# A change to a kernel

A Trainium2 kernel in raw Bass. Each change is traced through the code before it is run; then its result is given, and at the end why.

## The inputs

From the reference program:

~~~python
kernel_name = 'mk_gnn_preln_d2_gnn_r64_d3a5fb'
~~~

The reference program's inputs, by name, type and shape:

~~~text
x: float32 [100000, 128]
src: int32 [25000]
dst: int32 [25000]
edge_attr_32: float32 [25000, 32]
L0_gnn_epsilon: float32 [1]
L0_gnn_We: float32 [32, 128]
L0_gnn_be: float32 [128]
L0_gnn_W1: float32 [128, 128]
L0_gnn_b1: float32 [128]
L0_gnn_g1: float32 [128]
L0_gnn_beta1: float32 [128]
L0_gnn_W2: float32 [128, 128]
L0_gnn_b2: float32 [128]
L0_gnn_g2: float32 [128]
L0_gnn_beta2: float32 [128]
L1_gnn_W: float32 [128, 128]
L1_gnn_b: float32 [128]
~~~

## The kernel

This version passes the check below. Parts that the changes do not touch are left out, as marked.

~~~python
import concourse.bass as bass
from concourse import mybir
from contextlib import ExitStack
def preln_gin_then_gcn(nc, x, src, dst, edge_attr, epsilon, We, be, W1, b1, g1, beta1,
                       W2, b2, g2, beta2, Wl, bl, out):
    f32, f16, i32 = mybir.dt.float32, mybir.dt.float16, mybir.dt.int32
    ALU = mybir.AluOpType
    ACT = mybir.ActivationFunctionType
    N, D = x.shape
    E, DE = edge_attr.shape
    P = 128
    J = 4
    GE = P * J
    NG = 2 * -(-E // (2 * GE))
    NTILE = NG * J
    G1, G2 = 5, 8
# ... lines 17 to 19 left out
    C = 8
    BN = P * C
    NB = -(-N // BN)
    TAIL = N - BN
    SEEN = ((NB - 1) * BN - TAIL) // C
    CN = 2 * C
    NBIG = -(-N // (P * CN))
    SEEN_BIG = (NBIG * P * CN - N) // CN
    BANK = 512
    PAD = N + G2 * P
    ROWS = out.shape[0]
    EPS = 1e-5
    QB = 9
    QW = 1 << QB
    HALVES = -(-(PAD + 1) // (QW * P))
    B = 6
# ... lines 36 to 46 stand in the diff
    assert NB % B == 2 and NG == NBIG + 1 and (NBIG * P * CN - N) % CN == 0
    assert ROWS > PAD and (ROWS - N) % P == 0 and NG - 2 == GFULL and TREST > 0 and G1 <= G2
    assert ((NB - 1) * BN - TAIL) % C == 0 and TFULL // J == GFULL
    table = out
    dis_tab = nc.dram_tensor("inv_sqrt_degree", (HALVES * P * QW, 1), f32, kind="Internal").ap()
    y1_s = nc.dram_tensor("y1_feature_major", (NB, P, BN), f32, kind="Internal").ap()
    def wait(eng, sem, value):
        if not (isinstance(value, int) and value <= 0):
            eng.wait_ge(sem, value)
# ... lines 56 to 70 left out
    def node_rows(t, k, lo=0):
        base = TAIL if tail(k) else BN * k
        return t[bass.ds(base + lo * C, (P - lo) * C), :].rearrange("(p c) d -> p (c d)", c=C)
    def kept(t, k):
        return t[:, bass.ds(k, 1), :].rearrange("p a f -> p (a f)")
    def spilled(t, k):
        return t[bass.ds(k, 1), :, :].rearrange("a p f -> p (a f)")
    def flat(t):
        return t[:, :, :].rearrange("p a f -> p (a f)")
    ctx = ExitStack()
    with ctx:
        def sem(name):
            return ctx.enter_context(nc.semaphore(name))
        def sems(name, n):
            return [sem(f"{name}{m}") for m in range(n)]
        def spilt_sems(name):
            return {u: sem(f"{name}{u}") for u in SPILT}
# ... lines 88 to 94 left out
        src_i = sb("src_i", [P, NG, J], i32)
        dst_i = sb("dst_i", [P, NG, J], i32)
        src_k = sb("src_k", [P, NG, J])
        dst_k = sb("dst_k", [P, NG, J])
        norm = ring("norm", 2, [P, NG, J])
# ... lines 100 to 110 left out
        need = sb("need", [1, NG], i32)
        big = sb("big", [P, max(NG * J * D + 3 * HALVES * QW, NKEPT * BN)])
        FREE = max(3 * HALVES * QW, NKEPT * BN - NG * J * D)
        spare = big[:, 0:FREE]
        msgs = big[:, FREE:FREE + NG * J * D].rearrange("p (g f) -> p g f", g=NG)
        ykept = big[:, 0:NKEPT * BN].rearrange("p (n f) -> p n f", n=NKEPT)
        psum = [ctx.enter_context(nc.psum_tensor(f"psum{n}", [P, 2 * BANK], f32)) for n in range(4)]
        pool_go = sem("pool_go"); dve_go = sem("dve_go")
        top_max = sem("top_max"); top_turned = sem("top_turned"); top_row = sem("top_row")
        s_kin = sems("s_kin", 2); s_pad = sem("s_pad"); s_same = sem("s_same"); s_gap = sem("s_gap"); s_hop = sem("s_hop"); s_dest = sem("s_dest")
        s_tot = sem("s_tot"); s_pay = sem("s_pay"); s_sent = sems("s_sent", 2); s_landed = sem("s_landed")
        place_scope = ctx.enter_context(ExitStack())
        seen = sb("s_seen", [P, NTILE], f32, place_scope); gap = sb("s_gap_", [P, NTILE], f32, place_scope); hop = sb("s_hop_", [P, NTILE], f32, place_scope)
        dest = sb("s_dest_", [P, NTILE], i32, place_scope)
# ... lines 125 to 131 stand in the diff
            if g:
                pool.wait_ge(s_sent[(g - 1) % 2], 16 * G1 * ((g - 1) // 2 + 1))
                pool.sem_inc(s_landed, 1)
            pool.sem_inc(pool_go, 1)
            for j in range(G1):
                t = g * G1 + j
                pool.indirect_dma_start(
                    out=table[:, :], out_offset=bass.IndirectOffsetOnAxis(ap=dest[:, t:t + 1], axis=0),
                    in_=flat(msgs)[:, t * D:(t + 1) * D], in_offset=None, compute_op=ALU.add).then_inc(s_sent[g % 2], 16)
        def pairs(same, j, lo, hi):
            base = j * (j + 1) // 2
            return same[:, (base + lo) * P:(base + hi) * P]
        def tiles(t, g):
            return t[:, g * G1:(g + 1) * G1]
        def first_tiles(n):
            return flat(dst_k)[:, 0:n * G1].rearrange("p (g j) -> p g j", j=G1)
        def start_places(dve):
            dve.tensor_tensor(gap[:, :].rearrange("p (g j) -> p g j", j=G1),
                              trash[:, 0:G1].rearrange("p (a j) -> p a j", a=1).broadcast_to((P, NS, G1)),
                              first_tiles(NS), ALU.subtract).then_inc(s_gap, 1)
            dve.wait_ge(s_gap, 1)
        def compare(dve, g, same, keyT):
            dve.wait_ge(s_kin[g % 2], 16 * (g // 2 + 1))
            wait(dve, s_tot, g - len(same) + 1)
            if g == LASTS:
                dve.memset(keyT[g % 2][:, E - g * G1 * P:G1 * P], PAD).then_inc(s_pad, 1)
                dve.wait_ge(s_pad, 1)
            for j in range(G1):
                t = g * G1 + j
                dve.scalar_tensor_tensor(out=pairs(same[g % len(same)], j, 0, j + 1), in0=keyT[g % 2][:, 0:(j + 1) * P],
                                         scalar=flat(dst_k)[:, t:t + 1], in1=upto[:, (G2 - 1 - j) * P:G2 * P],
                                         op0=ALU.is_equal, op1=ALU.mult, accum_out=seen[:, t:t + 1]).then_inc(s_same, 1)
        def place(dve, g):
            dve.wait_ge(s_same, G1 * (g + 1))
            dve.scalar_tensor_tensor(out=tiles(hop, g), in0=tiles(seen, g), scalar=1.0, in1=tiles(gap, g),
                                     op0=ALU.not_equal, op1=ALU.mult).then_inc(s_hop, 1)
            dve.wait_ge(s_hop, g + 1)
            dve.tensor_tensor(tiles(dest, g), tiles(hop, g), tiles(flat(dst_k), g), ALU.add).then_inc(s_dest, 1)
        def sums(pe, g, same, tot, depth):
            pe.wait_ge(s_same, G1 * (g + 1))
            wait(pe, s_pay, g - depth + 1)
            for o in range(G1):
                for j in range(o, G1):
                    t = g * G1 + j
                    m = nc.tensor.matmul(tot[:, o * D:(o + 1) * D], pairs(same[g % len(same)], j, o, o + 1),
                                         flat(msgs)[:, t * D:(t + 1) * D], start=(j == o), stop=(j == G1 - 1))
            m.then_inc(s_tot, 1)
        def keep(act, g, tot):
            act.wait_ge(s_tot, g + 1)
            act.activation(flat(msgs)[:, g * G1 * D:(g + 1) * G1 * D], tot[:, 0:G1 * D], ACT.Copy,
                           scale=sign[:, 0:1]).then_inc(s_pay, 1)
        with ExitStack() as edge_scope:
# ... lines 184 to 186 left out
            RN = 4
# ... lines 188 to 199 left out
            params = sem("params"); indices = sem("indices"); cleared = sem("cleared"); const = sem("const")
            rows_f = sem("rows_f"); turned = sem("turned"); keys = sem("keys"); placed = sem("placed"); sized = sem("sized"); emptied = sem("emptied"); wl_turned = sem("wl_turned")
            N_PARAMS = 2 * J + 4 + 1 + 7
            TA = min(P, NTILE); TB = NTILE - TA
            with ExitStack() as scope:
# ... lines 205 to 213 left out
                with nc.Block() as block:
# ... lines 215 to 265 left out
                    def _(dve):
# ... lines 267 to 271 left out
                        for n, (k, i) in enumerate(((src_k, src_i), (dst_k, dst_i))):
                            dve.tensor_copy(flat(i), psum[n][:, 0:NTILE]).then_inc(placed, 1)
                            dve.tensor_copy(flat(k), psum[n][:, 0:NTILE]).then_inc(turned, 1)
# ... lines 275 to 278 left out
                        dve.tensor_scalar(eps1[:, 0:1], epst[:, :], 1.0, None, ALU.add).then_inc(sized, 1)
# ... lines 280 to 282 left out
                        dve.tensor_scalar(sign[:, 0:1], eps1[:, 1:2], -2.0, 1.0, ALU.mult, ALU.add).then_inc(sized, 1)
                        dve.wait_ge(sized, 6)
                        dve.tensor_scalar(gain[:, 0:CN], unit[:, :], eps1[:, 0:1], sign[:, 0:1], ALU.mult, ALU.mult).then_inc(sized, 1)
                        dve.tensor_scalar(w1[:, :], w1_raw[:, :], sign[:, 0:1], None, ALU.mult).then_inc(sized, 1)
# ... lines 287 to 298 left out
            n_st = sem("n_st"); n_ch = sem("n_ch"); n_ap = sem("n_ap"); n_mn = sem("n_mn"); n_mv = sem("n_mv"); n_sd = sem("n_sd"); n_iv = sem("n_iv")
            n_rs = sem("n_rs"); n_nm = sem("n_nm"); n_h = sem("n_h"); n_out = sems("n_out", RN); n_landed = sem("n_landed")
            g_ea = sems("g_ea", RN); g_xs = sems("g_xs", 2); g_h = sem("g_h"); g_msg = sem("g_msg")
            g_tp = sem("g_tp"); g_tc = sem("g_tc"); g_ef = sem("g_ef"); g_er = sem("g_er")
            with ExitStack() as scope:
# ... lines 304 to 316 left out
                same_e = ring("e_same", 2, [P, PAIRS * P], f32, scope); keyT_e = [sb("e_key", [P, G1 * P], i32, scope), spare[:, 3 * wide:3 * wide + G1 * P].bitcast(i32)]
                top = sb("e_top", [P, EARLY], f32, scope); peak = sb("e_peak", [EARLY, 1], f32, scope)
                row = ring("e_row_", 2, [1, EARLY], i32, scope); need_0 = sb("need_0", [1, EARLY], i32, scope)
                def has_block(k):
                    return 0 <= k < NBIG
                def from_col(k):
                    return 0 if has_block(k) else CN
                def edges_of(k):
# ... lines 325 to 331 stand in the diff
                        def load(k):
                            u = k % RN
                            if has_block(k) and k >= EARLY_BIG:
# ... lines 335 to 341 left out
                            if g is not None:
                                wait(sp, s_same, G1 * (g - 1))
# ... lines 344 to 357 left out
                        def store(k):
                            sp.wait_ge(n_h, 2 * (k + 1))
                            lo = SEEN_BIG if k == NBIG - 1 else 0
                            sp.dma_start(big_rows(table, k, lo), hb[k % 2][lo:P].rearrange("p c d -> p (c d)")).then_inc(n_out[k % RN], 16)
# ... lines 362 to 368 left out
                    def _(pool):
                        for g in range(NG):
                            wait(pool, g_xs[g % 2], 16 * J * (g // 2))
                            pool.sem_inc(pool_go, 1)
                            for j in range(J):
                                pool.indirect_dma_start(
                                    out=msgs[:, g, j * D:(j + 1) * D], out_offset=None, in_=x[:, :],
                                    in_offset=bass.IndirectOffsetOnAxis(ap=src_i[:, g, j:j + 1], axis=0)).then_inc(g_xs[g % 2], 16)
# ... lines 377 to 381 left out
                    def _(dve):
# ... lines 383 to 393 left out
                        def chains(k, m):
                            if k is not None:
                                u, lo = k % RN, from_col(k)
                                even, odd = st[u][:, lo:COLS, 0:3], st[u][:, lo:COLS, 3:6]
                                dve.wait_ge(n_st, COLS * k + COLS - lo)
                                dve.tensor_tensor(apart[:, lo:COLS], even[:, :, 1], odd[:, :, 1], ALU.subtract).then_inc(n_ap, 1)
                            if m is not None:
                                v, at = m % RN, from_col(m)
                                dve.wait_ge(n_sd, m + 1)
                                dve.reciprocal(iv[v][:, at:COLS], sd[v][:, at:COLS]).then_inc(n_iv, 1)
                            if k is not None:
                                dve.wait_ge(n_ap, k + 1)
                                dve.scalar_tensor_tensor(out=between[:, lo:COLS], in0=apart[:, lo:COLS], scalar=D / 4, in1=apart[:, lo:COLS],
                                                         op0=ALU.mult, op1=ALU.mult).then_inc(n_ch, 1)
                                dve.tensor_tensor(within[:, lo:COLS], even[:, :, 2], odd[:, :, 2], ALU.add).then_inc(n_ch, 1)
                            if m is not None:
                                dve.wait_ge(n_iv, m + 1)
                                dve.tensor_tensor(rs[v][:, at:COLS], gain[:, at:COLS], iv[v][:, at:COLS], ALU.mult).then_inc(n_rs, 1)
                            if k is not None:
                                dve.tensor_tensor(means[u][:, lo:COLS], even[:, :, 1], odd[:, :, 1], ALU.add).then_inc(n_mn, 1)
                                dve.wait_ge(n_ch, 2 * (k + 1))
                                dve.tensor_tensor(var[u][:, lo:COLS], between[:, lo:COLS], within[:, lo:COLS], ALU.add).then_inc(n_mv, 1)
                            if m is not None:
                                dve.wait_ge(n_rs, m + 1)
                                dve.wait_ge(n_mn, m + 1)
                                dve.scalar_tensor_tensor(out=nm[v][:, at:COLS], in0=means[v][:, at:COLS], scalar=-0.5, in1=rs[v][:, at:COLS],
                                                         op0=ALU.mult, op1=ALU.mult).then_inc(n_nm, 1)
                        def messages(g):
# ... lines 422 to 430 left out
                            dve.scalar_tensor_tensor(out=msgs[:, g, :], in0=flat(hs), scalar=0.0, in1=flat(ef[g % 2]),
                                                     op0=ALU.max, op1=ALU.add).then_inc(g_msg, 1)
                        def blocks_needed(step):
                            if step == 0:
                                dve.tensor_reduce(top[:, :], first_tiles(EARLY), mybir.AxisListType.X, ALU.max).then_inc(top_max, 1)
                            if step == 1:
                                dve.wait_ge(top_turned, 1)
                                dve.tensor_reduce(peak[:, :], psum[3][0:EARLY, 0:P], mybir.AxisListType.X, ALU.max).then_inc(top_max, 1)
                            if step == 2:
                                dve.wait_ge(top_turned, 2)
                                dve.tensor_copy(row[0][:, :], psum[3][0:1, BANK:BANK + EARLY]).then_inc(top_row, 1)
# ... lines 442 to 444 left out
                                dve.tensor_scalar(need_0[:, :], row[1][:, :], 1.0, float(NBIG), ALU.add, ALU.min).then_inc(top_row, 1)
# ... lines 446 to 463 left out
                    def _(act):
                        def root(k):
                            u, lo = k % RN, from_col(k)
                            act.wait_ge(n_mv, k + 1)
                            act.activation(sd[u][:, lo:COLS], var[u][:, lo:COLS], ACT.Sqrt, bias=lneps[:, 0:1], scale=1.0 / D).then_inc(n_sd, 1)
# ... lines 469 to 471 left out
                        def apply(k):
# ... lines 473 to 476 left out
                            for c in range(CN):
                                a = act.activation(hb[k % 2][:, c, :], xb[u][:, c, :], ACT.Relu, bias=nm[u][:, c:c + 1],
                                                   scale=rs[u][:, c:c + 1])
# ... lines 480 to 484 left out
                        def features(g):
                            act.wait_ge(g_ef, g + 1)
                            wait(act, g_msg, g - 1)
                            act.activation(flat(ef[g % 2]), ef_p[g % EP], ACT.Relu).then_inc(g_er, 1)
# ... lines 489 to 507 left out
                    def _(pe):
                        def features(g):
# ... lines 510 to 513 left out
                            nc.tensor.transpose(eaT_p[g % EP], flat(ea[u]), ident[:, :]).then_inc(g_tp, 1)
# ... lines 515 to 518 left out
                        for k in range(NG):
                            features(k)
                            if k == 1:
                                pe.wait_ge(top_max, 1)
                                nc.tensor.transpose(psum[3][0:EARLY, 0:P], top[:, :], ident[:, :]).then_inc(top_turned, 1)
                            if k == 2:
                                pe.wait_ge(top_max, 2)
                                nc.tensor.transpose(psum[3][0:1, BANK:BANK + EARLY], peak[:, :], ident[0:EARLY, 0:EARLY]).then_inc(top_turned, 1)
# ... lines 527 to 539 left out
        bn_chain = sem("bn_chain"); bn_root = sem("bn_root")
        def batch_norm(dve, n, mvt, tmp):
# ... lines 542 to 545 left out
            link(dve.bn_aggr(mvt[:, 0:2], flat(stat)), 1)
            dve.wait_ge(bn_root, n + 1)
            link(dve.reciprocal(tmp[:, 1:2], tmp[:, 0:1]), 2)
            link(dve.tensor_tensor(bn_s[:, n:n + 1], g, tmp[:, 1:2], ALU.mult), 3)
            link(dve.tensor_tensor(tmp[:, 2:3], mvt[:, 0:1], b, ALU.add), 4)
            link(dve.tensor_tensor(tmp[:, 3:4], b, tmp[:, 2:3], ALU.subtract), 5)
            link(dve.scalar_tensor_tensor(out=bn_t[:, n:n + 1], in0=tmp[:, 3:4], scalar=bn_s[:, n:n + 1], in1=beta,
                                          op0=ALU.mult, op1=ALU.add), 6)
        def bn_square_root(act, n, mvt, tmp):
            act.wait_ge(bn_chain, 6 * n + 1)
            act.activation(tmp[:, 0:1], mvt[:, 1:2], ACT.Sqrt, bias=lneps[:, 0:1]).then_inc(bn_root, 1)
        def kept_y(i, u):
# ... lines 558 to 571 stand in the diff
        rows = [rows_all[:, u * BN:(u + 1) * BN].rearrange("p (c d) -> p c d", c=C) for u in range(B)]
        ys = [work[:, n * BN:(n + 1) * BN] for n in range(len(SPILT))]
        feats, zb = ([work[:, (len(SPILT) + n) * BN:(len(SPILT) + n + 1) * BN] for n in range(m, m + 2)] for m in (0, 2))
        y1_in = spilt_sems("y1_in"); p3_xin = sems("p3_xin", DEEP)
        def load_y1(sp, sem, i, u):
            sp.dma_start(ys[SPILT.index(u)][:, :], spilled(y1_s, B * i + u)).then_inc(sem[u], 16)
        more_rows = [spare[:, n * BN:(n + 1) * BN].rearrange("p (c d) -> p c d", c=C) for n in range(DEEP - B)]
        def x2_rows(k):
            return rows[k % B] if k < WIDER else (rows + more_rows)[k % DEEP]
        def row_user_before(k):
            return k - B if k < WIDER + B else k - DEEP
        def load_x(sp, k):
            sp.dma_start(x2_rows(k).rearrange("p c d -> p (c d)"), node_rows(x, k)).then_inc(p3_xin[k % DEEP], 16)
# ... lines 585 to 591 stand in the diff
        with ExitStack() as scope:
            mvt = sb("mvt1", [P, 2], f32, scope); tmp = sb("tmp1", [P, 4], f32, scope)
            size = PAIRS * P
            SAME = 3
            RW = HALVES * P
            assert SAME * size <= (len(SPILT) + 2) * BN and HALVES == 2 and QW == BANK
            same = [work[:, v * size:(v + 1) * size] for v in range(SAME)]
            used = {"rows": 0, "work": SAME * size}
            def scratch(n, dt=f32, home="rows"):
                lo = used[home]
                used[home] = lo + n
                whole = {"rows": rows_all, "work": work}[home]
                assert used[home] <= whole.shape[1]
# ... lines 605 to 617 stand in the diff
            tot_p = [psum[0], psum[1]]
            def kept_slot(k):
                return len(KEPT) * (k // B) + KEPT.index(k % B)
# ... lines 621 to 640 stand in the diff
                        u = k % B
                        if in_sbuf(u):
                            return
                        sp.wait_ge(p1_ev, k + 1)
                        sp.dma_start(spilled(y1_s, k), ys[SPILT.index(u)][:, :]).then_inc(p1_out[u], 16)
                    for k in range(NB):
                        wait(sp, p1_tp, k - B + 1)
                        sp.wait_ge(s_landed, sp.value_load(need_1[0:1, k:k + 1], min_val=1, max_val=NS))
                        sp.dma_start(rows[k % B].rearrange("p c d -> p (c d)"), node_rows(table, k)).then_inc(p1_in[k % B], 16)
                        if k >= LAG:
                            store(k - LAG)
                    for k in range(NB - LAG, NB):
                        store(k)
# ... lines 654 to 658 left out
                def _(pool):
                    pool.iota(iota_i, pattern=[[1, QW]], base=0, channel_multiplier=0).then_inc(a_iota, 1)
                    pool.iota(number_i, pattern=[[1, 1]], base=1, channel_multiplier=1).then_inc(w_iota, 1)
                    pool.iota(ends_i, pattern=[[BN, NB]], base=BN, channel_multiplier=0).then_inc(w_iota, 1)
                    pool.wait_ge(a_iota, 1)
                    pool.tensor_copy(iota_f, iota_i).then_inc(a_iota, 1)
                    pool.wait_ge(w_iota, 2)
                    pool.tensor_copy(number, number_i).then_inc(w_iota, 1)
                    pool.tensor_copy(ends, ends_i).then_inc(w_iota, 1)
                    for g in range(EARLY, NS):
                        if g > FILL:
                            if g == FILL + 1:
                                pool.wait_ge(dis_ready, 16 * HALVES)
                            gather_degrees(pool, EACH * (g - FILL - 1), EACH * (g - FILL))
                        scatter(pool, g)
                    pool.wait_ge(s_sent[(NS - 1) % 2], 16 * G1 * ((NS - 1) // 2 + 1))
                    pool.sem_inc(s_landed, 1)
                    gather_degrees(pool, EACH * (NS - FILL - 1), DEG_1)
                @block.vector
                def _(dve):
                    def split_keys():
                        dve.tensor_copy(key_i, flat(src_k)).then_inc(a_half, 1)
                        dve.wait_ge(a_half, 1)
                        dve.tensor_scalar(half_i[0], key_i, QB, None, ALU.logical_shift_right).then_inc(a_half, 1)
# ... lines 683 to 725 stand in the diff
                    dve.wait_ge(p1_bn, NB)
                    batch_norm(dve, 0, mvt, tmp)
                @block.tensor
                def _(pe):
# ... lines 730 to 739 stand in the diff
                        wait(pe, p1_hT, k - 1)
                        for c in range(C):
                            m = nc.tensor.transpose(psum[k % 2][:, c * P:(c + 1) * P], rows[k % B][:, c, :], ident[:, :])
# ... lines 743 to 756 stand in the diff
                    pe.wait_ge(w_step, 4)
                    pe.wait_ge(a_dis, 2)
                    turn(0)
# ... lines 760 to 769 left out
                def _(act):
                    def keep_y(k):
                        u = k % B
                        act.wait_ge(p1_y, k + 1)
                        if in_sbuf(u):
                            last_tile = ((kept_slot(k) + 1) * BN - FREE - 1) // D
                            if last_tile >= 0:
                                act.wait_ge(s_landed, min(last_tile, NTILE - 1) // G1 + 1)
                        else:
# ... lines 779 to 788 stand in the diff
                        act.activation(feats[k % 2], psum[k % 2][:, :], ACT.Copy).then_inc(p1_hT, 1)
                        if k:
                            keep_y(k - 1)
                    keep_y(NB - 1)
                    bn_square_root(act, 0, mvt, tmp)
        p2_z = sem("p2_z"); p2_y = sem("p2_y"); p2_bn = sem("p2_bn")
        with ExitStack() as scope:
            mvt = sb("mvt2", [P, 2], f32, scope); tmp = sb("tmp2", [P, 4], f32, scope)
            top = sb("b_top", [P, NG], f32, scope); peak = sb("b_peak", [NG, 1], f32, scope); row = ring("b_row_", 2, [1, NG], i32, scope)
            with nc.Block() as block:
# ... lines 799 to 812 left out
                def _(pool):
                    gather_degrees(pool, DEG_1, DEG_2)
                @block.scalar
                def _(act):
                    def relu(i, u):
# ... lines 818 to 824 left out
                        act.activation(feats[u % 2][:, :], y, ACT.Relu, bias=bn_t[:, 0:1], scale=bn_s[:, 0:1]).then_inc(p2_z, 1)
# ... lines 826 to 843 left out
                def _(dve):
# ... lines 845 to 848 left out
                    def blocks_needed():
# ... lines 850 to 855 left out
                        dve.tensor_scalar(row[1][:, :], row[0][:, :], BN.bit_length() - 1, None, ALU.logical_shift_right).then_inc(top_row, 1)
                        dve.wait_ge(top_row, 5)
                        dve.tensor_scalar(need[:, :], row[1][:, :], 1.0, float(NB), ALU.add, ALU.min).then_inc(top_row, 1)
# ... lines 859 to 862 left out
        p3_z1 = sem("p3_z1"); p3_y = sem("p3_y"); p3_z = sem("p3_z")
        p3_zb = sem("p3_zb"); p3_tp = sem("p3_tp"); p3_x2 = sem("p3_x2"); p3_out = sems("p3_out", DEEP)
        p3_landed = sem("p3_landed"); m_xs = sems("m_xs", 2)
        m_x2 = sem("m_x2"); m_st = sem("m_st"); m_mv = sem("m_mv"); m_sd = sem("m_sd")
        m_rs = sem("m_rs"); m_nm = sem("m_nm"); m_h = sem("m_h"); m_tp = sem("m_tp"); m_hT = sem("m_hT"); m_w = sem("m_w"); m_msg = sem("m_msg")
        m_norm = sem("m_norm"); t_same_ = sem("t_same_")
        t_hop = sem("t_hop"); t_dest = sem("t_dest"); t_tot = sem("t_tot"); t_pay = sem("t_pay"); t_sent = sems("t_sent", 2)
        with ExitStack() as scope:
            place_at = [0]
            def later(n):
                lo = place_at[0]
                place_at[0] = lo + n
                assert place_at[0] <= work.shape[1]
                return work[:, lo:lo + n]
# ... lines 877 to 879 left out
            hT = [later(GE) for v in range(RH)]
            st = ring("m_st_", R, [P, J, 6], f32, scope); mv = ring("m_mv_", R, [P, J, 2], f32, scope); sd = ring("m_sd_", R, [P, J], f32, scope)
            rs = ring("m_rs_", R, [P, J], f32, scope); nm = ring("m_nm_", R, [P, J], f32, scope)
# ... lines 883 to 888 stand in the diff
            size = G2 * (G2 + 1) // 2 * P
            same = [later(size), spare[:, 0:size], rows_all[:, 0:size]]
            keyT = [spare[:, n * BN:n * BN + G2 * P].bitcast(i32) for n in (DEEP - B, DEEP - B - 1)]
            assert size <= (DEEP - B - 1) * BN and G2 * P <= BN and FREE >= (DEEP - B + 1) * BN
            assert NM * G2 == NTILE and LASTM == NM - 1 and G2 % J == 0
            def pairs(v, j, lo, hi):
                base = j * (j + 1) // 2
                return same[v][:, (base + lo) * P:(base + hi) * P]
            def tiles(t, g):
                return t[:, g * G2:(g + 1) * G2]
            with nc.Block() as block:
                @block.sync
                def _(sp):
# ... lines 902 to 911 left out
                    def store(k):
                        sp.wait_ge(p3_x2, k + 1)
                        lo = SEEN if tail(k) else 0
                        sp.dma_start(node_rows(out, k, lo), x2_rows(k)[lo:P].rearrange("p c d -> p (c d)")).then_inc(p3_out[k % DEEP], 16)
# ... lines 916 to 936 left out
                    for k in range(seen_landed, NB):
                        landed(k)
                    for g in range(1, NM):
# ... lines 940 to 946 stand in the diff
                        pool.wait_ge(p3_landed, pool.value_load(need[0:1, g:g + 1], min_val=1, max_val=NB))
                        wait(pool, m_xs[g % 2], 16 * J * (g // 2))
                        pool.sem_inc(pool_go, 1)
                        for j in range(J):
                            pool.indirect_dma_start(
                                out=msgs[:, g, j * D:(j + 1) * D], out_offset=None, in_=out[:, :],
                                in_offset=bass.IndirectOffsetOnAxis(ap=dst_i[:, g, j:j + 1], axis=0)).then_inc(m_xs[g % 2], 16)
                    for v in range(2):
                        pool.wait_ge(m_xs[v], 16 * J * NG // 2)
                    for g in range(NM):
# ... lines 957 to 962 stand in the diff
                            pool.indirect_dma_start(
                                out=out[:, :], out_offset=bass.IndirectOffsetOnAxis(ap=dest[:, g * G2 + j:g * G2 + j + 1], axis=0),
                                in_=flat(msgs)[:, (g * G2 + j) * D:(g * G2 + j + 1) * D], in_offset=None, compute_op=ALU.add).then_inc(t_sent[g % 2], 16)
# ... lines 966 to 968 left out
                def _(dve):
                    def bias(k):
                        dve.wait_ge(p3_z, k + 1)
                        dve.tensor_scalar(zb[k % 2][:, :], zb[k % 2][:, :], cols[:, 6:7], None, ALU.add).then_inc(p3_zb, 1)
                    bias(0)
                    for k in range(NB):
                        if k + 1 < NB:
                            bias(k + 1)
# ... lines 977 to 979 left out
                        dve.tensor_tensor(r, psum[2 + k % 2][:, :], r, ALU.add).then_inc(p3_x2, 1)
                    def stats(k):
# ... lines 982 to 984 left out
                        dve.tensor_tensor(x2[u][:, :, :], msgs[:, k, :].rearrange("p (j d) -> p j d", j=J),
                                          blB[:, :].rearrange("p (a d) -> p a d", a=1).broadcast_to((P, J, D)), ALU.subtract).then_inc(m_x2, 1)
# ... lines 987 to 994 left out
                    def invert(k):
                        u = k % R
                        dve.wait_ge(m_sd, k + 1)
                        dve.reciprocal(rs[u][:, :], sd[u][:, :]).then_inc(m_rs, 1)
                        dve.wait_ge(m_rs, k + 1)
                        dve.scalar_tensor_tensor(out=nm[u][:, :], in0=mv[u][:, :, 0], scalar=-1.0, in1=rs[u][:, :],
# ... lines 1001 to 1006 stand in the diff
                                          ALU.mult).then_inc(m_msg, 1)
                    def compare(g):
                        v = g % len(same)
                        dve.wait_ge(s_kin[g % 2], 16 * (NS // 2 + g // 2 + 1))
# ... lines 1011 to 1017 left out
                        for j in range(G2):
                            t = g * G2 + j
                            dve.scalar_tensor_tensor(out=pairs(v, j, 0, j + 1), in0=keyT[g % 2][:, 0:(j + 1) * P], scalar=flat(src_k)[:, t:t + 1],
                                                     in1=upto[:, (G2 - 1 - j) * P:G2 * P], op0=ALU.is_equal, op1=ALU.mult,
                                                     accum_out=seen[:, t:t + 1]).then_inc(t_same_, 1)
                    def place(g):
                        dve.wait_ge(t_same_, G2 * (g + 1))
                        dve.scalar_tensor_tensor(out=tiles(hop, g), in0=tiles(seen, g), scalar=1.0, in1=tiles(gap, g),
# ... lines 1026 to 1033 stand in the diff
                    dve.wait_ge(m_norm, 1)
                    dve.wait_ge(s_gap, 2)
                    stats(0)
                    stats(1)
# ... lines 1038 to 1052 left out
                def _(act):
                    def relu1(i, u):
# ... lines 1055 to 1061 left out
                        act.activation(feats[u % 2][:, :], y, ACT.Relu, bias=bn_t[:, 0:1], scale=bn_s[:, 0:1]).then_inc(p3_z1, 1)
                    def step(i, u):
# ... lines 1064 to 1068 left out
                        act.activation(zb[u % 2][:, :], psum[u % 2][:, :], ACT.Relu, bias=bn_t[:, 1:2], scale=bn_s[:, 1:2]).then_inc(p3_z, 1)
                    relu1(0, 0)
                    steps(act, NB, B, step, 2)
                    def root(k):
                        act.wait_ge(m_mv, k + 1)
                        act.activation(sd[k % R][:, :], mv[k % R][:, :, 1], ACT.Sqrt, bias=lneps[:, 0:1]).then_inc(m_sd, 1)
                    def relu(k):
# ... lines 1076 to 1078 left out
                        for j in range(J):
                            a = act.activation(hs[w][:, j, :], x2[u][:, j, :], ACT.Relu, bias=nm[u][:, j:j + 1],
                                               scale=rs[u][:, j:j + 1])
                        a.then_inc(m_h, 1)
                    def keep(g):
                        act.wait_ge(t_tot, g + 1)
                        act.activation(flat(msgs)[:, g * G2 * D:(g + 1) * G2 * D], tot_p[:, :], ACT.Copy).then_inc(t_pay, 1)
# ... lines 1086 to 1168 left out
~~~

## The check

Each version is built for the chip and then run in the instruction-level simulator with its race detector on. The run must end, and the outputs must be finite and agree with the reference within bounds. A version can fail by a data race, a semaphore race, a deadlock, NaN or inf, wrong values, a read of memory that it has not written, or a refusal by the build. The simulator fills memory that was never written with NaN and refuses most reads of bytes that still belong to an earlier tile.

## Change 1, to the kernel above

~~~diff
--- before.py
+++ after.py
@@ -36,11 +36,12 @@
     KEPT = (2, 5)
     SPILT = [u for u in range(B) if u not in KEPT]
     NKEPT = NB // B * len(KEPT)
-    EARLY, FIRST_AT, SPACING = 12, 10, 3
-    FILL = 23
-    EACH = 5
-    DEG_1 = 170
-    DEG_2 = 330
+    EARLY, PLACED, FIRST_AT, SPACING = 8, 12, 10, 3
+    CHUNKS = 3
+    EACH = 2
+    DEG_1 = 96
+    DEG_2 = 256
+    LATE_TILES = 40
     LAG = 4
     DEEP, WIDER = 12, 24
     R, RH = 3, 2
@@ -125,7 +126,7 @@
         NS = NTILE // G1
         LASTS = E // (P * G1)
         PAIRS = G1 * (G1 + 1) // 2
-        assert NS * G1 == NTILE and LASTS == NS - 1 and NS <= P and NB <= P and EARLY < LASTS
+        assert NS * G1 == NTILE and LASTS == NS - 1 and NS <= P and NB <= P and EARLY <= PLACED < LASTS
         def scatter(pool, g):
             pool.wait_ge(s_pay, g + 1)
             pool.wait_ge(s_dest, g + 1)
@@ -325,7 +326,7 @@
                     return msgs[:, k, :].rearrange("p (j d) -> p j d", j=J)
                 def early_at(k):
                     g, rest = divmod(k - FIRST_AT, SPACING)
-                    return g if rest == 0 and 0 <= g < EARLY else None
+                    return g if rest == 0 and 0 <= g < PLACED else None
                 with nc.Block() as block:
                     @block.sync
                     def _(sp):
@@ -558,14 +559,15 @@
             return kept(ykept, len(KEPT) * i + KEPT.index(u))
         def in_sbuf(u):
             return u in KEPT
-        d_got = sem("d_got"); dis_ready = sem("dis_ready")
+        d_got = sem("d_got"); d_late = sem("d_late"); dis_ready = sem("dis_ready")
         def gather_degrees(pool, lo, hi):
             for q in range(lo, hi):
                 n, t = divmod(q, NTILE)
-                ends = (src_i, dst_i)[n]
+                ends = (dst_i, src_i)[n]
                 pool.indirect_dma_start(
                     out=flat(norm[n])[:, t:t + 1], out_offset=None, in_=dis_tab[:, :],
-                    in_offset=bass.IndirectOffsetOnAxis(ap=flat(ends)[:, t:t + 1], axis=0)).then_inc(d_got, 16)
+                    in_offset=bass.IndirectOffsetOnAxis(ap=flat(ends)[:, t:t + 1], axis=0)).then_inc(
+                        d_got if q < 2 * NTILE - LATE_TILES else d_late, 16)
         pass_scope = ExitStack()
         rows_all = sb("rows", [P, B * BN], f32, pass_scope)
         work = sb("work", [P, (len(SPILT) + 4) * BN], f32, pass_scope)
@@ -585,7 +587,7 @@
         def in_first_turn(i):
             return isinstance(i, int) and i == 0
         w_min = sem("w_min"); w_turned = sem("w_turned"); w_step = sem("w_step"); w_iota = sem("w_iota")
-        a_hot = sem("a_hot"); a_used = sem("a_used"); a_deg = sem("a_deg"); a_rt = sem("a_rt")
+        a_hot = sem("a_hot"); a_step = sem("a_step"); a_used = sem("a_used"); a_deg = sem("a_deg"); a_rt = sem("a_rt")
         a_dis = sem("a_dis"); a_iota = sem("a_iota"); a_half = sem("a_half")
         p1_in = sems("p1_in", B); p1_tp = sem("p1_tp"); p1_hT = sem("p1_hT"); p1_y = sem("p1_y"); p1_bn = sem("p1_bn")
         p1_ev = sem("p1_ev"); p1_out = spilt_sems("p1_out")
@@ -605,13 +607,15 @@
                 t = whole[:, lo:lo + n]
                 return t if dt == f32 else t.bitcast(dt)
             keyT = [scratch(G1 * P, i32) for v in range(2)]
-            hot_r = [scratch(RW // 2, f16) for j in range(G1)]
-            hot_c = [scratch(QW // 2, f16) for j in range(G1)]
+            twice = rows_all[:, used["rows"]:used["rows"] + HALVES * QW]
+            hot_r = [scratch(RW // 2, f16) for j in range(2 * G1)]
+            step_c = [scratch(QW // 2, f16) for j in range(2 * G1)]
             iota_i, iota_f = scratch(QW, i32), scratch(QW // 2, f16)
-            key_i, half_i, half_f = scratch(NTILE, i32), [scratch(NTILE, i32) for v in range(2)], [scratch(NTILE) for v in range(2)]
-            inv = scratch(HALVES * QW)
             least = scratch(NS, home="work"); floor = scratch(1, home="work"); number_i = scratch(1, i32, "work"); number = scratch(1, home="work")
             ends_i, ends = scratch(NB, i32, "work"), scratch(NB, home="work")
+            key_i, half_i = scratch(NTILE, i32, "work"), [scratch(NTILE, i32, "work") for v in range(2)]
+            half_f = [scratch(NTILE, home="work") for v in range(2)]
+            inv = scratch(HALVES * QW, home="work")
             before = scratch(NB, home="work"); latest = scratch(1, home="work")
             need_1 = sb("need_1", [1, NB], i32, scope)
             deg_p = psum[3][:, :]
@@ -621,20 +625,26 @@
             def y1_home(k):
                 return ykept[:, kept_slot(k), :] if in_sbuf(k % B) else ys[SPILT.index(k % B)]
             def counted(g):
-                done = (g - EARLY) * NS // (NS - EARLY)
-                return range(done, (g + 1 - EARLY) * NS // (NS - EARLY))
+                done = CHUNKS * (g - PLACED)
+                return range(min(done, NS), min(done + CHUNKS, NS))
+            COUNTED = PLACED + -(-NS // CHUNKS)
+            FILL = COUNTED - 4
+            assert COUNTED + 2 < NS
             with nc.Block() as block:
                 @block.sync
                 def _(sp):
-                    for g in range(EARLY, NS):
+                    def degrees():
+                        sp.wait_ge(a_dis, 2)
+                        for h in range(HALVES):
+                            sp.dma_start(dis_tab[h * P * QW:(h + 1) * P * QW, :].rearrange("(p q) a -> p (q a)", q=QW),
+                                         inv[:, h * QW:(h + 1) * QW]).then_inc(dis_ready, 16)
+                    for g in range(PLACED, NS):
+                        if g == COUNTED + 2:
+                            degrees()
                         n = E - LASTS * G1 * P if g == LASTS else G1 * P
                         wait(sp, s_same, G1 * (g - 1))
                         sp.dma_start(keyT[g % 2][:, 0:n], dst[G1 * P * g:G1 * P * g + n].rearrange(
                             "(a e) -> a e", a=1).broadcast_to((P, n))).then_inc(s_kin[g % 2], 16)
-                    sp.wait_ge(a_dis, 2)
-                    for h in range(HALVES):
-                        sp.dma_start(dis_tab[h * P * QW:(h + 1) * P * QW, :].rearrange("(p q) a -> p (q a)", q=QW),
-                                     inv[:, h * QW:(h + 1) * QW]).then_inc(dis_ready, 16)
                     sp.wait_ge(dis_ready, 16 * HALVES)
                     sp.wait_ge(w_step, 4)
                     def store(k):
@@ -683,43 +693,52 @@
                         dve.tensor_scalar(half_i[1], key_i, QW - 1, None, ALU.bitwise_and).then_inc(a_half, 1)
                         dve.wait_ge(a_half, 3)
                         dve.tensor_copy(half_f[0], half_i[0]).then_inc(a_half, 1)
-                        dve.tensor_copy(half_f[1], half_i[1]).then_inc(a_half, 1)
+                        dve.tensor_scalar(half_f[1], half_i[1], 0.5, None, ALU.add).then_inc(a_half, 1)
                         dve.wait_ge(a_half, 5)
                         dve.wait_ge(a_iota, 2)
                     def one_hots(g):
-                        wait(dve, a_used, G1 * g)
+                        wait(dve, a_used, G1 * (g - 1))
                         for j in range(G1):
                             t = G1 * g + j
-                            dve.tensor_scalar(hot_r[j], iota_f[:, 0:RW], half_f[0][:, t:t + 1], None, ALU.is_equal).then_inc(a_hot, 1)
-                            dve.tensor_scalar(hot_c[j], iota_f, half_f[1][:, t:t + 1], None, ALU.is_equal).then_inc(a_hot, 1)
+                            dve.tensor_scalar(hot_r[t % (2 * G1)], iota_f[:, 0:RW], half_f[0][:, t:t + 1], None, ALU.is_equal).then_inc(a_hot, 1)
+                    def inverse_roots():
+                        dve.wait_ge(a_used, NTILE)
+                        for h in range(HALVES):
+                            lo, hi = h * QW, (h + 1) * QW
+                            dve.tensor_copy(inv[:, lo:hi], deg_p[:, lo:hi]).then_inc(a_deg, 1)
+                            dve.wait_ge(a_deg, 3 * h + 1)
+                            dve.tensor_tensor(twice[:, lo:hi - 1], inv[:, lo:hi - 1], inv[:, lo + 1:hi], ALU.subtract).then_inc(a_deg, 1)
+                            dve.tensor_tensor(twice[:, hi - 1:hi], inv[:, hi - 1:hi], inv[:, lo:lo + 1], ALU.add).then_inc(a_deg, 1)
+                        dve.wait_ge(a_deg, 3 * HALVES)
+                        dve.tensor_scalar(inv, twice, 0.5, 1.0, ALU.mult, ALU.max).then_inc(a_deg, 1)
+                        dve.wait_ge(a_rt, 1)
+                        dve.reciprocal(inv, inv).then_inc(a_dis, 1)
+                        dve.wait_ge(a_dis, 1)
+                        dve.scalar_tensor_tensor(out=inv, in0=twice, scalar=0.0, in1=inv, op0=ALU.is_gt, op1=ALU.mult).then_inc(a_dis, 1)
                     dve.tensor_reduce(least, flat(dst_k).rearrange("p (g j) -> p g j", j=G1), mybir.AxisListType.X, ALU.min).then_inc(w_min, 1)
-                    for g in range(EARLY, NS):
+                    for g in range(PLACED, NS):
                         compare(dve, g, same, keyT)
                         place(dve, g)
-                        if g == EARLY:
+                        if g == PLACED:
                             split_keys()
                         for n in counted(g):
                             one_hots(n)
-                        if g == EARLY:
+                        if g == COUNTED:
+                            inverse_roots()
+                        if g == PLACED:
                             dve.wait_ge(w_turned, 1)
                             dve.tensor_reduce(floor[0:NS], psum[2][0:NS, 0:P], mybir.AxisListType.X, ALU.min).then_inc(w_min, 1)
                             dve.wait_ge(w_min, 2)
                             dve.wait_ge(w_iota, 4)
                             dve.tensor_scalar(before[0:NS], ends[0:NS], floor[0:NS], number[0:NS], ALU.is_gt, ALU.mult).then_inc(w_step, 1)
-                        if g == EARLY + 1:
+                        if g == PLACED + 1:
                             dve.wait_ge(w_turned, 2)
                             dve.tensor_reduce(latest[0:NB], psum[2][0:NB, P:P + NS], mybir.AxisListType.X, ALU.max).then_inc(w_step, 1)
-                        if g == EARLY + 2:
+                        if g == PLACED + 2:
                             dve.wait_ge(w_turned, 3)
                             dve.tensor_scalar(need_1[:, :], psum[2][0:1, BANK:BANK + NB], 1.0, None, ALU.max).then_inc(w_step, 1)
                             dve.wait_ge(w_step, 3)
                             dve.memset(need_1[:, NB - 1:NB], NS).then_inc(w_step, 1)
-                    dve.wait_ge(a_used, NTILE)
-                    dve.tensor_scalar(inv, deg_p, 1.0, None, ALU.max).then_inc(a_deg, 1)
-                    dve.wait_ge(a_rt, 1)
-                    dve.reciprocal(inv, inv).then_inc(a_dis, 1)
-                    dve.wait_ge(a_dis, 1)
-                    dve.scalar_tensor_tensor(out=inv, in0=deg_p, scalar=0.0, in1=inv, op0=ALU.is_gt, op1=ALU.mult).then_inc(a_dis, 1)
                     for k in range(NB):
                         dve.wait_ge(p1_ev, k + 1)
                         take_stats(dve, k, y1_home(k)).then_inc(p1_bn, 1)
@@ -730,10 +749,11 @@
                     def counts(g):
                         for j in range(G1):
                             t = G1 * g + j
-                            pe.wait_ge(a_hot, 2 * (t + 1))
+                            pe.wait_ge(a_hot, t + 1)
+                            pe.wait_ge(a_step, t + 1)
                             for h in range(HALVES):
-                                m = nc.tensor.matmul(deg_p[:, h * QW:(h + 1) * QW], hot_r[j][:, h * P:(h + 1) * P],
-                                                     hot_c[j], start=(t == 0), stop=(t == NTILE - 1))
+                                m = nc.tensor.matmul(deg_p[:, h * QW:(h + 1) * QW], hot_r[t % (2 * G1)][:, h * P:(h + 1) * P],
+                                                     step_c[t % (2 * G1)], start=(t == 0), stop=(t == NTILE - 1))
                             m.then_inc(a_used, 1)
                     def turn(k):
                         pe.wait_ge(p1_in[k % B], 16 * (k // B + 1))
@@ -743,14 +763,14 @@
                         m.then_inc(p1_tp, 1)
                     pe.wait_ge(w_min, 1)
                     nc.tensor.transpose(psum[2][0:NS, 0:P], least, ident[:, :]).then_inc(w_turned, 1)
-                    for g in range(EARLY, NS):
+                    for g in range(PLACED, NS):
                         sums(pe, g, same, tot_p[g % 2], 2)
                         for n in counted(g):
                             counts(n)
-                        if g == EARLY:
+                        if g == PLACED:
                             pe.wait_ge(w_step, 1)
                             nc.tensor.transpose(psum[2][0:NB, P:P + NS], before[0:NS], ident[0:NS, 0:NS]).then_inc(w_turned, 1)
-                        if g == EARLY + 1:
+                        if g == PLACED + 1:
                             pe.wait_ge(w_step, 2)
                             nc.tensor.transpose(psum[2][0:1, BANK:BANK + NB], latest[0:NB], ident[0:NB, 0:NB]).then_inc(w_turned, 1)
                     pe.wait_ge(s_pay, NS)
@@ -779,10 +799,21 @@
                             wait(act, p1_out[u], 16 * (k // B))
                             wait(act, p1_bn, k - B + 1)
                         act.activation(y1_home(k), psum[2 + k % 2][:, :], ACT.Copy).then_inc(p1_ev, 1)
-                    for g in range(EARLY, NS):
+                    def steps_c(n):
+                        if n == 0:
+                            act.wait_ge(a_half, 5)
+                            act.wait_ge(a_iota, 2)
+                        wait(act, a_used, G1 * (n - 1))
+                        for j in range(G1):
+                            t = G1 * n + j
+                            act.activation(step_c[t % (2 * G1)], iota_f, ACT.Sign, bias=half_f[1][:, t:t + 1], scale=-1.0).then_inc(a_step, 1)
+                    for g in range(PLACED, NS):
+                        for n in counted(g):
+                            steps_c(n)
                         keep(act, g, tot_p[g % 2])
-                    act.wait_ge(a_deg, 1)
-                    act.activation(inv, inv, ACT.Sqrt).then_inc(a_rt, 1)
+                        if g == COUNTED:
+                            act.wait_ge(a_deg, 3 * HALVES + 1)
+                            act.activation(inv, inv, ACT.Sqrt).then_inc(a_rt, 1)
                     for k in range(NB):
                         act.wait_ge(p1_tp, k + 1)
                         wait(act, p1_y, k - 1)
@@ -883,6 +914,8 @@
             hT_p = [psum[0][:, 0:BANK], psum[0][:, BANK:2 * BANK], psum[1][:, 0:BANK]]
             w_p = [psum[2][:, 0:BANK], psum[2][:, BANK:2 * BANK], psum[1][:, BANK:2 * BANK]]
             tot_p = psum[3]
+            FIRST_LATE = 2 * NTILE - LATE_TILES
+            IN_TIME = NG - LATE_TILES // J
             NM = NTILE // G2
             MS = G2 // J
             LASTM = E // (P * G2)
@@ -940,7 +973,7 @@
                         keys(g)
                 @block.gpsimd
                 def _(pool):
-                    gather_degrees(pool, DEG_2, 2 * NTILE)
+                    gather_degrees(pool, DEG_2, FIRST_LATE)
                     for g in range(NG):
                         slot = min((FREE + (g + 1) * J * D - 1) // BN, NKEPT - 1)
                         pool.wait_ge(p3_z1, B * (slot // len(KEPT)) + KEPT[slot % len(KEPT)] + 1)
@@ -957,6 +990,9 @@
                         pool.wait_ge(t_pay, g + 1)
                         pool.wait_ge(t_dest, g + 1)
                         if g:
+                            if EACH * g <= LATE_TILES:
+                                wait(pool, d_late, 16 * EACH * (g - 1))
+                                gather_degrees(pool, FIRST_LATE + EACH * (g - 1), FIRST_LATE + EACH * g)
                             pool.wait_ge(t_sent[(g - 1) % 2], 16 * G2 * ((g - 1) // 2 + 1))
                         pool.sem_inc(pool_go, 1)
                         for j in range(G2):
@@ -1001,6 +1037,10 @@
                                                  op0=ALU.mult, op1=ALU.mult).then_inc(m_nm, 1)
                     def weigh(k):
                         dve.wait_ge(m_w, k + 1)
+                        if k >= IN_TIME:
+                            dve.wait_ge(d_late, 16 * J * (k - IN_TIME + 1))
+                            dve.tensor_tensor(norm[0][:, k, :], norm[0][:, k, :], norm[1][:, k, :], ALU.mult).then_inc(m_norm, 1)
+                            dve.wait_ge(m_norm, k - IN_TIME + 2)
                         dve.tensor_tensor(msgs[:, k, :].rearrange("p (j d) -> p j d", j=J),
                                           w_p[k % R].rearrange("p (j d) -> p j d", j=J),
                                           norm[0][:, k:k + 1, :].rearrange("p a j -> p j a").broadcast_to((P, J, D)),
@@ -1026,8 +1066,8 @@
                                                  op0=ALU.not_equal, op1=ALU.mult).then_inc(t_hop, 1)
                         dve.wait_ge(t_hop, g + 1)
                         dve.tensor_tensor(tiles(dest, g), tiles(hop, g), tiles(flat(src_k), g), ALU.add).then_inc(t_dest, 1)
-                    dve.wait_ge(d_got, 16 * 2 * NTILE)
-                    dve.tensor_tensor(norm[0][:, :, :], norm[0][:, :, :], norm[1][:, :, :], ALU.mult).then_inc(m_norm, 1)
+                    dve.wait_ge(d_got, 16 * FIRST_LATE)
+                    dve.tensor_tensor(norm[0][:, 0:IN_TIME, :], norm[0][:, 0:IN_TIME, :], norm[1][:, 0:IN_TIME, :], ALU.mult).then_inc(m_norm, 1)
                     dve.tensor_tensor(gap[:, :].rearrange("p (g j) -> p g j", j=G2),
                                       trash[:, :].rearrange("p (a j) -> p a j", a=1).broadcast_to((P, NM, G2)),
                                       flat(src_k).rearrange("p (g j) -> p g j", j=G2), ALU.subtract).then_inc(s_gap, 1)
~~~

### Trace

1. Hunks, in order.
- Constants: EARLY 12→8, PLACED=12, CHUNKS=3, EACH=2, DEG_1=96, DEG_2=256, LATE_TILES=40; FILL becomes derived.
- Assert and `early_at` use PLACED.
- `gather_degrees`: dst first, new semaphore `d_late`.
- New `a_step`; scratch layout in `rows_all` and `work` (`twice`, 10 `hot_r`, 10 `step_c`; keys, halves and `inv` moved to `work`).
- `counted`, COUNTED, FILL; SP sends degrees at g == COUNTED+2.
- DVE: halves +0.5, `one_hots` makes rows only, `inverse_roots` moves inside the loop.
- PE: `counts` on `a_hot` and `a_step`. ACT: `steps_c`, Sqrt inside the loop.
- Last pass: FIRST_LATE, IN_TIME, late gathers between scatters, late products in `weigh`.

2. Sizes. The asserts (NB % 6 == 2, NG == NBIG+1, HALVES == 2, multiples of 5 and 8) fit N=100000, E=25000, D=128: NB=98, NG=50, NTILE=200, NS=40, NM=25, LASTS=39. These sizes are inferred. Then COUNTED=12+14=26, FILL=22, FIRST_LATE=360, IN_TIME=40; 28 < 40 holds.

3. Space. Rows: keyT 1280, hot_r 10·128=1280, step_c 10·256=2560, iota 512+256, total 5888 of 6144. Work: 5760 for `same`, 43 (least, floor, two numbers), 196 (ends), 1000 (key and halves), 1024 (inv), 99, total 8122 of 8192. Both scratch asserts hold. `twice` is columns 1280–2303, inside `hot_r` 1280–2559.

4. Does `twice` overwrite one-hots still in use? `inverse_roots` begins with `dve.wait_ge(a_used, NTILE)`, so all 200 tiles' matmuls have completed. Closed.

5. Arithmetic. Sign(c+0.5−q) is +1 for q ≤ c and −1 after. Differences S[q]−S[q+1] are twice the count at q; the last column, S[511]+S[0], is twice the count at 511. 0.5·twice clipped at 1, then Sqrt, reciprocal and the mask `twice > 0` give the old value. Values 0..511 and ±1 are exact in fp16, and PSUM sums in fp32. Sign is an activation function in the Trainium skill's ScalarE page's budget list; the bias is a [P,1] fp32 operand.

6. `a_deg`: h=0 copy 1, then 2 and 3; h=1 waits 4, then 5 and 6; wait 6; clip gives 7. ACT waits 3·2+1=7. `a_rt` 1, then `a_dis` 1 and 2; SP waits 2. Every read after a write on DVE has its wait, as the Trainium skill's VectorE page demands.

7. Ring of 10. Group n reuses the slots of n−2; `wait(..., a_used, G1 * (n - 1))` means counts(n−2) done, in both DVE and ACT. n=2 waits 5; n=39 waits 190. PE waits t+1 on both semaphores. First `steps_c` waits `a_half` 5 and `a_iota` 2, covering `half_f` and `iota_f`.

8. Deadlock inside the loop? At g=12, ACT does steps 0–2 before keep(12), while PE does sums(12) then counts 0–2; sums(12) needs s_pay 11, already reached. At g=24, steps_c(38) needs a_used 185, counts(36); PE reaches it after sums(24), needing s_pay 23, which ACT gave at g=22. DVE issues compare(24) and one_hots before any wait that needs keep(24). At g=25 only n=39 remains; g=26 and later are empty. inverse_roots at 26 needs a_used 200 (g=25) and ACT's Sqrt after keep(26), which needs compare(26), already issued. SP at g=28 waits a_dis, having loaded keys through 27. Pool waits dis_ready at g=23, and none of these depends on pool behind that wait. No cycle.

9. The degree block formerly followed all compares on DVE, so `dis_ready` also implied that compare(39) had read keyT. Now it implies only compare(26). SP's `rows[0]` load writes columns 0–1023, over keyT[0] (0–639) and part of keyT[1] (640–1279). What else orders it? SP has issued key load 39, then waits w_step 4 and s_landed ≥ need_1[0]. In `scatter`, `pool.wait_ge(s_pay, g + 1)` precedes the `s_landed` increment, so s_landed = 39 needs s_pay 40, hence compare(39) complete; 40 needs the same. A need_1[0] of 38 or less leaves compare(39) unordered. need_1[0] is one more than the last group holding a dst under 1024. If dst is drawn uniformly, group 38's 640 edges miss 1024 of 100000 nodes with probability about 0.0014. If dst were sorted, need_1[0] could be small and the race real. `setup_inputs` is not printed; closed for uniform draws only.

10. Other reuse after the loop: feats and ys lie over `same` and small scratch, written by ACT after keep(39), whose s_tot 40 covers the sums. `half_f` reads ended before a_used 200. PE waits a_dis 2 before turn(0), so psum[3] is not rewritten while DVE reads it. deg banks differ from tot banks psum[0], psum[1] and from psum[2].

11. EARLY 8 with PLACED 12: groups 8–11 are compared and kept in the edge block, with scatters in the next block, `for g in range(EARLY, NS)`. `top`, `row`, `need_0` are 8 long for 8 scatters. The edge block's loops are partly left out. PE, DVE, ACT and SP start at 12, continuing s_kin, s_same, s_tot and s_pay at their old values.

12. Degree gathers: g=23 takes 0–1, g=39 takes 32–33; then 34–95, 96–255, 256–359, then 360–399 in pairs for scatters g=1..20. All 400 once; d_got gets 360·16, as DVE waits. The swap of dst and src only swaps factors of the product.

13. Late part: q=360 is norm[1], t=160, k=40. weigh(40) waits d_late 64, four gathers; pool issues a pair only after the earlier pairs are whole (g=3 waits 64), so 64 cannot be reached by mixed increments. m_norm goes 1→2 with a wait for 2; k=49 waits 640 and m_norm 11. norm[0] late tiles were in d_got.

14. weigh(49) needs pair 20, issued in scatter 20 after t_pay 21 and t_dest 21, which need k ≤ 41. weigh(41) needs pair 4, from k ≤ 9. place(20) must precede weigh(49) on DVE; that loop is left out, but eight trips of slack separate weigh(41) from weigh(49).

15. Forecast: no certain fault. The riskiest access is the `rows[0]` load over keyT, ordered for uniformly drawn dst by `s_landed` through `pool.wait_ge(s_pay, g + 1)`. The runner-up is a data race there if dst is ordered.

Verdict before the run: it passes the check (chance of passing: 75 in 100).

### Result

The version failed with a data race.

~~~text
RaceCondition: Single-core race (core 0)
WRITE(rows) without proper synchronization with prior op READ(rows) which is DVE instruction #2147, but this WRITE is only synchronized with DVE instructions through #2141. The current op is SDMA packets on HWDGE queue of SP (qSPDynamicHW) engines 0,1,2,3,4,5,6,7,8,9,10,11,12,13,14,15 (#254 on engine 0).
Prior Instruction I-8803 : DVE TensorScalarPtr out=[dt.float32@work_set+4608:[[8192, 128], [1, 512]], dt.float32@s_seen_set+193:[[200, 128], [1, 1]]] in=[dt.int32@rows_set:[[6144, 128], [1, 512]], dt.float32@dst_k_set+193:[[200, 128], [1, 1]], dt.float32@upto_set+512:[[1024, 128], [1, 512]]] op0=AluOpType.is_equal reverse0=False op1=AluOpType.mult reverse1=False apply_transpose=False is_tensor_scalar_addr=False is_scalar_tensor_tensor=True is_tensor_tensor_scan=False negate_second_output=False  update:S[s_same]++1
Current Instruction I-5991 :  SP DMACopy wait:S[s_landed]>=R[SP_tmp_load_need_1_5981] out=[dt.float32@rows_set:[[6144, 128], [1, 1024]]] in=[dt.float32@out_0_dram_set:[[1024, 128], [1, 1024]]] queue=qSPDynamicHW mode=Copy oob_is_err=True cce_op=AluOpType.bypass single_packet=False ant_dge_precooked=True  update:S[p1_in0]+=16
~~~

## Trying a fix

Step 9 found it: the read is compare(38), t=193, on keyT[0], columns 0–511; the write is the rows[0] load. #2141, likely the last compare of group 37, matches key load 39's wait. The load needs the whole of `s_same`, independent of need_1, placed before every rows load.

~~~diff
--- before.py
+++ after.py
@@ -647,4 +647,5 @@
                             "(a e) -> a e", a=1).broadcast_to((P, n))).then_inc(s_kin[g % 2], 16)
                     sp.wait_ge(dis_ready, 16 * HALVES)
+                    sp.wait_ge(s_same, G1 * NS)
                     sp.wait_ge(w_step, 4)
                     def store(k):
~~~

`s_same` reaches 200 only after compare(39), so both keyT buffers are finished before rows[0] and rows[1] are loaded. All key loads stand before the wait, so it adds no deadlock cycle; the last pass counts on `t_same_` instead. The one-hots, `twice` and iota are already ordered by `a_dis`. The remaining risk is a hidden fault in the late gathers or in the left-out order of compare, place and weigh. Chance of passing: 85 in 100.

The patched version passed the check.

The run confirms that ordering the `rows` loads behind `s_same` 200 removes the race, and it met no second fault in the late gathers; the patched version was not run on a chip. The patch cures the fault: `rows[0]` overlaps both `keyT` buffers, so it needs `compare(39)` done. It gives up the overlap of early `rows` loads with the last compares. The run does not show the value read from `need_1`.

## Why change 1 failed

For accesses that do not depend on that data, such as the compares' reads of `keyT`, a wait whose value is read from data orders, over all inputs, only what the least value that it can read orders. For `need_1[0]` that is 1, by `ALU.max` with 1.0 and `min_val=1`. Before the change, `sp.wait_ge(a_dis, 2)` stood behind the whole DVE loop and so behind every compare; with `inverse_roots` at `g == COUNTED` it no longer does. The Trainium skill's architecture page calls unsynchronised access to one memory a real hazard, so a chip could compare against overwritten keys (not run).

The trace in hindsight. Step 9 found the pair of buffers and the lost wait, then closed the suspicion with "closed for uniform draws only". It assumed that `dst` is drawn uniformly, so that `need_1[0]` would be 39 or 40; `setup_inputs` is not printed, and nothing printed supports that.

The printed code argues the other way: `value_load(..., min_val=1, max_val=NS)` allows a wait for one group, and `before` and `latest` exist to let early blocks go before the last scatter.

Step 9 also spoke only of `compare(39)`. The SP queue's own wait covers no more than `s_same` 190, so `compare(38)` is open as well once the value is 37 or less. Step 15 repeated the closure and named this race only as runner-up. The sums of step 3 and the counts of steps 7 and 8 hold on recount.

To carry over. When a change moves the producer of a semaphore earlier, list every buffer reuse that the old wait also covered, and let a register-valued wait close one only as far as the least value that the register can be shown to hold at that wait does.
